# A change to a kernel

A Trainium2 kernel in raw Bass for eight cores. Each change is traced through the code before it is run; then its result is given, and at the end why.

## The kernel

This version passes the check below. Parts that the changes do not touch are left out, as marked.

~~~python
import concourse.bass as bass
from concourse import mybir
from contextlib import ExitStack
F32 = mybir.dt.float32
F32R = mybir.dt.float32r
U8 = mybir.dt.uint8
I32 = mybir.dt.int32
ALU = mybir.AluOpType
ACT = mybir.ActivationFunctionType
AX = mybir.AxisListType
CORES = 8
P = 128
SEQS, SEQ, D, DC = 64 // CORES, 64, 128, 96
TILES = SEQS * SEQ // P
# ... lines 15 to 19 left out
A0, F0, A1, F1, A2, F2, A3, F3 = PHASES = range(8)
ATTENTION = (A0, A1, A2, A3)
EXPERT = (F0, F1, F2, F3)
HEADS, DH = 16, 8
HP = HEADS // 2
# ... lines 25 to 27 left out
KEYS3 = 2 * SEQ
MASKED = 1e30
EXPERTS = {F0: 32, F1: 8, F2: 8, F3: 4}
TOP = {F0: 6, F1: 2, F2: 2, F3: 2}
SHARED = {F0: 1, F1: 2, F2: 1}
CHUNKS = {F0: 17, F1: 18, F2: 9}
ROUTED = {p: CHUNKS[p] - SHARED[p] for p in CHUNKS}
SPREADS = {F0: 16, F1: 8, F2: 8}
# ... lines 36 to 40 left out
ROUTER_AT = {F0: slice(0, 32), F1: slice(32, 40), F2: slice(40, 48), F3: slice(48, 52)}
# ... lines 42 to 46 left out
PIECES = {F0: 4, F1: 3, F2: 2}
START = {(A0, 0): 0, (A0, 1): 11, (A1, 0): 37, (A1, 1): 54, (A2, 0): 72.3, (A2, 1): 90.3, (A3, 0): 102.5, (A3, 1): 120,
         (F0, 0): 12, (F0, 1): 28, (F1, 0): 49, (F1, 1): 66, (F2, 0): 83.5, (F2, 1): 101, (F3, 0): 116.6, (F3, 1): 133}
LOOP = {(F0, 0): 17, (F0, 1): 34, (F1, 0): 51.6, (F1, 1): 69.6, (F2, 0): 90, (F2, 1): 107.5}
# ... lines 51 to 81 left out
def in_turn(*programs):
    at = [[next(program), i] for i, program in enumerate(programs)]
    while at:
        soonest = min(at)
        try:
            soonest[0] = next(programs[soonest[1]])
        except StopIteration:
            at.remove(soonest)
def build(nc, A, out):
    with ExitStack() as ctx:
        K = allocate(nc, ctx, A, out)
# ... lines 93 to 111 left out
ROUTE_STEPS = {F0: 33 - 4, F1: 18 - 2, F2: 19 - 2, F3: 24 - 2}
CA, CB, CC, CD = 4, 5, 6, 7
D_BANK, R_BANK = 2, 3
def allocate(nc, ctx, A, out):
    K = Kernel()
    K.A, K.out = A, out
    def sb(name, shape, dt=F32):
        return ctx.enter_context(nc.sbuf_tensor(name, shape, dt))
# ... lines 120 to 125 left out
    K.ln = {}
    for name, phases in (("attention", ATTENTION), ("expert", EXPERT)):
# ... lines 128 to 133 left out
        L.x_done = signal(f"{name}_x_done", per(TG, *ATTENTION) if A0 in phases else per(1, F0, F1, F2) | {F3: TG})
# ... lines 135 to 140 left out
    K.yT_a = sb("yT_attention", [P, GC])
    K.yT_f = [sb(f"yT_expert_{i}", [P, GC]) for i in range(2)]
    K.q_psum = signal("q_psum", {A0: 1, A1: 1, A2: 2})
    K.q_ready = signal("q_ready", {A0: 1, A1: 1, A2: 2})
    K.kbd_ready = signal("kbd_ready", per(TG, A0, A1))
    K.s_psum = signal("s_psum", per(TG, *ATTENTION))
    K.max_steps = signal("max_steps", {A0: TG, A1: 2 * TG, A2: TG, A3: 2 * TG})
    K.shift_ready = signal("shift_ready", per(TG, *ATTENTION))
    K.probs_ready = signal("probs_ready", per(TG, *ATTENTION))
    K.pT_psum = signal("pT_psum", per(TG, *ATTENTION))
    K.pT_ready = signal("pT_ready", per(TG, *ATTENTION))
    K.av_psum = signal("av_psum", per(TG, *ATTENTION))
    K.sum_steps = signal("sum_steps", per(TG, *ATTENTION))
    K.out_ready = signal("out_ready", per(TG, *ATTENTION))
    K.oT_psum = signal("oT_psum", per(TG, A1, A2, A3))
    K.oT_ready = signal("oT_ready", per(TG, A1, A2, A3))
    K.proj_psum = signal("proj_psum", per(TG, A1, A2, A3))
    K.bias_added = signal("bias_added", per(1, *ATTENTION) | {F3: 1})
    K.qkv_psum = signal("qkv_psum", {A3: TG})
    K.qk_raw = signal("qk_raw", {A3: TG})
    K.squares = signal("squares", {A3: TG})
    K.vlat_ready = signal("vlat_ready", {A3: TG})
    K.rms_steps = signal("rms_steps", {A3: 2 * TG})
    K.rms_ready = signal("rms_ready", {A3: TG})
    K.qk_normed = signal("qk_normed", {A3: TG})
    K.qkT_psum = signal("qkT_psum", {A3: 2})
    K.qkT_ready = signal("qkT_ready", {A3: 2})
    K.gu_psum = signal("gu_psum", CHUNKS | {F3: 2 * TG})
    K.th_ready = signal("th_ready", CHUNKS)
    K.gate_made = signal("gate_made", CHUNKS)
    K.prod_made = signal("prod_made", CHUNKS)
    K.hid_made = signal("hid_made", {F0: ROUTED[F0], F1: ROUTED[F1]})
    K.yc_made = signal("yc_made", {F2: ROUTED[F2]})
    K.c_psum = signal("c_psum", {p: SPREADS[p] // 2 for p in CHUNKS})
    K.c_ready = signal("c_ready", {p: SPREADS[p] // 2 for p in CHUNKS})
    K.down_done = signal("down_done", CHUNKS | {F3: E3})
    K.dt_ready = signal("dt_ready", per(1, *CHUNKS))
    K.outT_psum = signal("outT_psum", per(1, *CHUNKS))
    K.logits_psum = signal("logits_psum", per(1, *EXPERT))
    K.logits_ready = signal("logits_ready", {F0: 1})
    K.exp_ready = signal("exp_ready", per(1, F1, F2, F3))
    K.route_steps = signal("route_steps", ROUTE_STEPS)
    K.cw_psum = signal("cw_psum", per(1, *CHUNKS))
    K.cw_steps = signal("cw_steps", per(1, *CHUNKS))
    K.cwT_ready = signal("cwT_ready", per(1, *CHUNKS))
    K.hid_ready = signal("hid_ready", {F3: Q3})
    K.sq_ready = signal("sq_ready", {F3: TG})
    K.var_steps = signal("var_steps", {F3: TG})
    K.rinv_ready = signal("rinv_ready", {F3: TG})
    K.z_ready = signal("z_ready", {F3: TG})
    K.zT_psum = signal("zT_psum", {F3: Q3})
    K.mix_steps = signal("mix_steps", {F3: E3})
    K.onorm_steps = signal("onorm_steps", {F3: 2 * TG + 2})
    K.onorm_factors = signal("onorm_factors", {F3: 1})
    K.ctx_loaded = once("ctx_loaded")
    K.ctxT_loaded = once("ctxT_loaded")
    K.x_loaded = once("x_loaded")
    K.columns_loaded = once("columns_loaded")
    K.rows_loaded = once("rows_loaded")
    K.first_c_loaded = once("first_c_loaded")
    K.first_loaded = once("first_loaded")
    K.router_loaded = once("router_loaded")
    K.w_c_loaded = once("w_c_loaded")
    K.w_x_loaded = once("w_x_loaded")
    K.mask_loaded = once("mask_loaded")
    K.experts_loaded = {p: once(f"experts_loaded_{p}") for p in EXPERTS}
    K.stored = once("stored")
    K.ctx_steps = once("ctx_steps")
    K.ctx_factors = once("ctx_factors")
    K.ctxn_ready = once("ctxn_ready")
    K.cT_psum = once("cT_psum")
    K.cT_ready = once("cT_ready")
    K.const_steps = once("const_steps")
    K.padded = once("padded")
    K.gates_ready = once("gates_ready")
    K.rows_scaled = once("rows_scaled")
    K.fill = once("fill")
    K.sel_ready = once("sel_ready")
    K.sel_steps = once("sel_steps")
    K.maskbias = once("maskbias")
    K.k_psum, K.k_ready = once("k_psum"), once("k_ready")
    K.v_psum, K.v_ready = once("v_psum"), once("v_ready")
    K.k2_psum, K.k2_ready = once("k2_psum"), once("k2_ready")
    K.v2_psum, K.v2_ready = once("v2_psum"), once("v2_ready")
    K.k3_psum, K.k3_raw = once("k3_psum"), once("k3_raw")
    K.k3_steps, K.k3_factors, K.k3_normed = once("k3_steps"), once("k3_factors"), once("k3_normed")
    K.k3T_psum, K.k3_ready = once("k3T_psum"), once("k3_ready")
    K.v3_psum, K.v3_ready = once("v3_psum"), once("v3_ready")
    K.w3_steps = once("w3_steps")
    K.bias3_psum = once("bias3_psum")
    K.bias3_steps = once("bias3_steps")
    K.X = sb("X", [P, TILES, D])
    K.mask_words = sb("mask_words", [P, TILES, SEQ // 4], I32)
    K.mask = K.mask_words[:, :, :].bitcast(U8)
    K.ident = sb("ident", [P, P])
    K.cols = sb("cols", [P, N_COLUMNS])
    K.rows = sb("rows", [P, N_ROWS])
    K.router = sb("router", [P, 52])
    K.logit_bias3 = sb("logit_bias3", [P, E3])
    K.w_first = sb("w_first", [P, D])
    K.w_first_c = sb("w_first_c", [P, 2 * D])
    K.w_x = sb("w_x", [P, 14 * D])
    K.w_c = sb("w_c", [P, 12 * D])
    K.ctx = sb("ctx", [P, TILES, DC])
    K.ctxn = sb("ctxn", [P, TILES, DC])
    K.cT = {A0: sb("cT_first", [P, COLS]), A1: sb("ctxT", [P, COLS]), A3: sb("cT_last", [P, COLS])}
    K.cT[A2] = K.cT[A1]
    K.cstats = sb("cstats", [P, TILES, 6])
    K.cmv = sb("cmv", [P, TILES, 2])
    K.crstd = sb("crstd", [P, 2, TILES])
    K.minus_half = sb("minus_half", [P, 32])
# ... lines 252 to 254 left out
    K.sel = {F0: sb("sel_pairs", [P, 16, P], F32R), F1: sb("sel_ones", [P, 8, P], F32R)}
    K.sel[F2] = K.sel[F1]
    K.cwT = {F0: sb("cwT_32", [P, GC], F32R), F1: sb("cwT_8", [P, GC], F32R)}
    K.cwT[F2] = K.cwT[F1]
    K.diag = sb("diag", [P, HP])
    K.kT = {p: sb(f"kT_{p}", [P, TILES, 2, SEQ]) for p in (A0, A1)}
    K.vd_small = sb("vd_small", [P, 2, TILES * 2 * HP * 2 * (DH + 1)])
    K.vd = {p: K.vd_small[:, i, :].rearrange("p (t y j x) -> p t y j x", t=TILES, y=2, j=HP)
# ... lines 263 to 265 left out
    K.k3 = sb("k3", [P, TILES, 2, 2, SEQ])
# ... lines 267 to 269 left out
    raw1 = sb("raw1", [P, CHUNKS[F1] * 3 * P])
    at = CHUNKS[F2] * 3 * P
    K.raw = {F0: raw[:, :], F1: raw1[:, :], F2: raw[:, 0:at]}
# ... lines 273 to 276 left out
    K.work = sb("work", [P, 8192])
# ... lines 278 to 299 left out
class Views:
    def __init__(self):
        self.at = {}
    def take(self, place, *shape):
        n = 1
        for x in shape:
# ... lines 306 to 309 left out
        assert v.shape[1] == n, (at, n)
        names = " ".join("abcde"[:len(shape)])
        if len(shape) > 1:
            v = v.rearrange(f"p ({names}) -> p {names}", **{n: x for n, x in zip("abcde", shape)})
        return v
def carve(K, p):
    V = Views()
    a, w = K.attn, K.work
    if p in (A0, A1):
        V.pT = [V.take(a, HP, P) for _ in range(2)]
        V.kbd = [V.take(a, 2, HP, SEQ) for _ in range(2)]
        V.probs = [V.take(a, HEADS, SEQ) for _ in range(2)]
# ... lines 322 to 326 left out
    if p == A2:
# ... lines 328 to 331 left out
        V.probs = [V.take(a, PAIRS2, 2, SEQ) for _ in range(2)]
# ... lines 333 to 369 left out
def half(x):
    return slice(SEQ * x, SEQ * (x + 1))
# ... lines 372 to 379 left out
def sync_program(nc, sp, K):
# ... lines 381 to 383 left out
    def load_experts(p):
        J, n = CHUNKS[p], PIECES[p]
        for i in range(n):
            lo, hi = (x * J // n * 3 * P for x in (i, i + 1))
            sp.dma_start(K.raw[p][:, lo:hi], A[f"experts_{p}"][:, lo:hi]).then_inc(K.experts_loaded[p], 16)
# ... lines 389 to 393 left out
    sp.dma_start(K.rows[:, :], A["rows"].to_broadcast([P, N_ROWS])).then_inc(K.rows_loaded, 16)
# ... lines 395 to 400 left out
    for x in range(2):
        sp.dma_start(K.mask_words[half(x), :, :], mask[x:x + 1].to_broadcast([SEQ, TILES, SEQ // 4]))\
            .then_inc(K.mask_loaded, 16)
    load_experts(F1)
# ... lines 405 to 422 left out
def normed_vector(nc, dve, K, p, g):
# ... lines 424 to 436 left out
    dve.tensor_scalar(L.rstd[:, 0, :], L.mv[:, :, 1], a, b, ALU.mult, ALU.add).then_inc(steps.sem, steps.one())
# ... lines 438 to 443 left out
    if p == F3:
# ... lines 445 to 450 left out
        dve.tensor_scalar(w, w, EPS, None, ALU.add).then_inc(steps.sem, steps.one())
    steps.ended()
def power(nc, pool, K, out, source, ready):
    pool.tensor_tensor(out, source, K.minus_half[:, 0:source.shape[1]], ALU.pow).then_inc(ready, 1)
def normed_pool(nc, pool, K, p, g):
# ... lines 456 to 459 left out
    if p in K.bias_row:
# ... lines 461 to 464 left out
        pool.tensor_tensor(x, x, K.bias_row[p].unsqueeze(1).to_broadcast([P, TG, D]), ALU.add)\
# ... lines 466 to 470 left out
def turn_rows(nc, K, bank, source):
    for i in range(TG):
        last = nc.tensor.transpose(bank[:, i * P:(i + 1) * P], source[:, i, :], K.ident[:, :])
# ... lines 474 to 483 left out
def residual(nc, dve, K, p, g, i, t, src):
# ... lines 485 to 487 left out
    dve.scalar_tensor_tensor(out=K.X[:, t, :], in0=src, scalar=K.gates[:, p // 2:p // 2 + 1], in1=K.X[:, t, :],
                             op0=ALU.mult, op1=ALU.add).then_inc(L.x_done.sem, 1)
# ... lines 490 to 496 left out
def small_context_tensor(nc, pe, K, p, at):
    W, mm, i = K.w[p], nc.tensor.matmul, ATTENTION.index(p)
    k_bank, v_bank = ((1, 2), (3, 0))[i]
    if p == A0:
        yield at
        pe.wait_ge(K.const_steps, 3)
        pe.wait_ge(K.ctxn_ready, 1)
        for t in range(TILES):
            last = nc.tensor.transpose(K.bank[0][0:DC, t * P:(t + 1) * P], K.ctxn[:, t, :], K.ident[:, :])
# ... lines 506 to 520 left out
    for t in range(TILES):
        for y in range(2):
            for h in range(2):
                cols = slice((2 * t + y) * n, (2 * t + y + 1) * n)
                last = mm(K.bank[v_bank][half(h), cols], K.cT[p][:, t * P + y * SEQ:t * P + (y + 1) * SEQ],
                          w[:, :, h, :], start=True, stop=True)
    last.then_inc(K.v_psum, 1)
def small_context_scalar(nc, act, K, p, at):
# ... lines 529 to 546 left out
    act.wait_ge(K.fill, VD_FILLED)
# ... lines 548 to 552 left out
def keys_spread_pool(nc, pool, K, p, g, i):
# ... lines 554 to 560 left out
    for y in range(2):
        last = pool.tensor_tensor(V.kbd[i][:, y, :, :], K.kT[p][:, t, y, :].unsqueeze(1).to_broadcast([P, HP, SEQ]),
                                  K.diag[:, :].unsqueeze(2).to_broadcast([P, HP, SEQ]), ALU.mult)
    last.then_inc(K.kbd_ready.sem, 1)
S_SMALL = ((CA, CB), (CA, CB))
PT_SMALL = ((CC, CD), (CA, CB))
O_SMALL, OT_SMALL = (CC, CA), (CD, CB)
def small_tensor(nc, pe, K, p, g):
    V, W, L, at = K.v[p], K.w[p], K.ln[p], START[p, g]
    bank, mm = K.bank, nc.tensor.matmul
    def scores(i):
# ... lines 572 to 577 left out
        for y in range(2):
            for x in range(2):
                last = mm(bank[banks[x]][half(y), :], V.q[half(x), i * P + y * SEQ:i * P + (y + 1) * SEQ],
                          kbd[half(x), y, :], start=True, stop=True)
        last.then_inc(K.s_psum.sem, 1)
    def turned(i):
        pe.wait_ge(K.probs_ready.sem, K.probs_ready.value(p, g, i + 1))
        pr = V.probs[i].rearrange("p h k -> p (h k)")
        for j in range(HP):
            last = nc.tensor.transpose(bank[PT_SMALL[i][j // 4]][:, (j % 4) * P:(j % 4 + 1) * P],
                                       pr[:, j * P:(j + 1) * P], K.ident[:, :])
# ... lines 589 to 597 left out
    def output_turned(i):
        pe.wait_ge(K.out_ready.sem, K.out_ready.value(p, g, i + 1))
        nc.tensor.transpose(bank[OT_SMALL[i]][:, 0:P], V.out[:, i, :], K.ident[:, :]).then_inc(K.oT_psum.sem, 1)
# ... lines 601 to 640 left out
def small_scalar(nc, act, K, p, g):
# ... lines 642 to 646 left out
    def turned(i):
        act.wait_ge(K.pT_psum.sem, K.pT_psum.value(p, g, i + 1))
        lo, hi = PT_SMALL[i]
        act.activation(V.pT[i], K.ps[:, lo:hi + 1, :].rearrange("p b (j q) -> p (b j) q", q=P), ACT.Copy)\
# ... lines 651 to 674 left out
def small_vector(nc, dve, K, p, g):
    V, at = K.v[p], START[p, g]
    per_tile = K.max_steps.counts[p] // TG
    def scores_of(i):
        lo, hi = S_SMALL[i]
        return K.ps[:, lo:hi + 1, :].rearrange("p b (h k) -> p (b h) k", k=SEQ)
# ... lines 681 to 689 left out
    def shift(i):
        dve.wait_ge(K.max_steps.sem, K.max_steps.value(p, g, (i + 1) * per_tile))
        mxb = V.max[:, i, :].unsqueeze(2).to_broadcast([P, HEADS, SEQ])
# ... lines 693 to 697 left out
    def outputs(i):
# ... lines 699 to 702 left out
        dve.tensor_tensor(V.out[:, i, :].rearrange("p (h d) -> p h d", h=HEADS), o[:, :, 0:DH],
                          V.rsum[:, i].unsqueeze(2).to_broadcast([P, HEADS, DH]), ALU.mult).then_inc(K.out_ready.sem, 1)
# ... lines 705 to 727 left out
def l2_context_tensor(nc, pe, K):
# ... lines 729 to 737 left out
    for t in range(TILES):
        yield CONTEXT + PAIRS2 + t
        pe.wait_ge(K.k2_ready, t + 1)
        for y in range(2):
            for h in range(2):
                last = mm(K.bank[banks[t]][half(h), y * n:(y + 1) * n], c[:, t * P + y * SEQ:t * P + (y + 1) * SEQ],
# ... lines 744 to 759 left out
def l2_tensor(nc, pe, K, g):
# ... lines 761 to 768 left out
    def scores(i):
        tiled_first(nc, K, bank[S_L2[i][0]], V.q[half(0), 0, i * P:(i + 1) * P], K.k2[half(0), 0, 0:8])
        for j in range(PAIRS2):
            for h in range(2):
                for y in range(2):
                    tok = slice((TG * g + i) * P + y * SEQ, (TG * g + i) * P + (y + 1) * SEQ)
                    last = mm(bank[S_L2[i][h]][half(y), j * SEQ:(j + 1) * SEQ],
                              V.q[half(h), j, i * P + y * SEQ:i * P + (y + 1) * SEQ], K.k2[half(h), j, tok],
                              start=True, stop=True)
        last.then_inc(K.s_psum.sem, 1)
    def turned(i):
        pe.wait_ge(K.probs_ready.sem, K.probs_ready.value(p, g, i + 1))
        for j in range(PAIRS2):
            last = nc.tensor.transpose(bank[PT_L2[i]][:, j * P:(j + 1) * P],
                                       V.probs[i][:, j, :, :].rearrange("p h k -> p (h k)"), K.ident[:, :])
# ... lines 784 to 794 left out
    def output_turned(i):
        pe.wait_ge(K.out_ready.sem, K.out_ready.value(p, g, i + 1))
        for j in range(PAIRS2):
            last = nc.tensor.transpose(bank[OT_L2[i]][:, j * P:(j + 1) * P],
                                       V.out[:, i, j, :, :].rearrange("p h d -> p (h d)"), K.ident[:, :])
# ... lines 800 to 822 left out
    if g == 0:
        pe.wait_ge(K.v2_ready, TILES)
        pe.wait_ge(K.fill, FILLED)
# ... lines 826 to 870 left out
def l2_vector(nc, dve, K, g):
    p = A2
    V, at = K.v[p], START[p, g]
    def scores_of(i):
        lo, hi = S_L2[i]
        return K.ps[:, lo:hi + 1, 0:PAIRS2 * SEQ].rearrange("p h (j k) -> p h j k", k=SEQ)
# ... lines 877 to 879 left out
    def shift(i):
        dve.wait_ge(K.max_steps.sem, K.max_steps.value(p, g, i + 1))
        dve.tensor_tensor(V.probs[i].rearrange("p j h k -> p h j k"), scores_of(i),
                          V.max[:, i, :, :].unsqueeze(3).to_broadcast([P, 2, PAIRS2, SEQ]), ALU.subtract)\
            .then_inc(K.shift_ready.sem, 1)
    def outputs(i):
        dve.wait_ge(K.av_psum.sem, K.av_psum.value(p, g, i + 1))
        lo, hi = O_L2[i]
        o = K.ps[:, lo:hi + 1, 0:PAIRS2 * (DH2 + 1)].rearrange("p h (j d) -> p h j d", j=PAIRS2)
        dve.reciprocal(V.rsum[:, i], o[:, :, :, DH2]).then_inc(K.sum_steps.sem, 1)
        dve.wait_ge(K.sum_steps.sem, K.sum_steps.value(p, g, i + 1))
        dve.tensor_tensor(V.out[:, i].rearrange("p j h d -> p h j d"), o[:, :, :, 0:DH2],
                          V.rsum[:, i].unsqueeze(3).to_broadcast([P, 2, PAIRS2, DH2]), ALU.mult).then_inc(K.out_ready.sem, 1)
# ... lines 893 to 911 left out
def l3_context_tensor(nc, pe, K):
# ... lines 913 to 919 left out
    for t in range(TILES):
        for y in range(2):
            n = (2 * t + y) % 4
            last = mm(K.bank[(CC, CD)[t // 2]][half(0), n * D:(n + 1) * D], c[:, t * P + y * SEQ:t * P + (y + 1) * SEQ],
# ... lines 924 to 927 left out
    for t in range(TILES):
        last = nc.tensor.transpose(K.bank[CB][:, t * P:(t + 1) * P], K.v[A3].knormed[:, t, :], K.ident[:, :])
# ... lines 930 to 946 left out
def l3_context_vector(nc, dve, K):
# ... lines 948 to 950 left out
    dve.wait_ge(K.fill, FILLED)
    dve.tensor_scalar(K.mb[:, :, 0:SEQ], K.mask, 1.0, MASKED, ALU.subtract, ALU.mult).then_inc(K.maskbias, 1)
    yield at + 1.5
    dve.wait_ge(K.k3_raw, 2)
    dve.tensor_reduce(V.kss, V.ksq.rearrange("p t (h d) -> p (t h) d", h=2), axis=AX.X, op=ALU.add).then_inc(K.k3_steps, 1)
# ... lines 956 to 959 left out
    dve.tensor_tensor(V.knormed.rearrange("p t (h d) -> p (t h) d", h=2), V.kraw.rearrange("p t (h d) -> p (t h) d", h=2),
                      V.krms.unsqueeze(2).to_broadcast([P, 2 * TILES, DH2]), ALU.mult).then_inc(K.k3_normed, 1)
# ... lines 962 to 969 left out
def l3_tensor(nc, pe, K, g):
# ... lines 971 to 973 left out
    def projected(i):
        b = bank[QKV_L3[i]]
        mm(b[:, 0:2 * D], K.yT_a[:, i * P:(i + 1) * P], W["qk"], start=True, stop=True)
        for y in range(2):
            last = mm(b[half(1), (2 + y) * D:(3 + y) * D], K.yT_a[:, i * P + y * SEQ:i * P + (y + 1) * SEQ], W["v"],
                      start=True, stop=True)
        last.then_inc(K.qkv_psum.sem, 1)
    def scores(i):
        t = TG * g + i
        tiled_first(nc, K, bank[S_L3[i][0]], V.q[half(0), i * P:(i + 1) * P], K.k3[half(0), t, 0, 0, 0:8])
        for y in range(2):
            for h in range(2):
                last = mm(bank[S_L3[i][h]][half(y), 0:KEYS3], V.q[half(h), i * P + y * SEQ:i * P + (y + 1) * SEQ],
                          K.k3[half(h), t, y, :, :].rearrange("p c k -> p (c k)"), start=True, stop=True)
        last.then_inc(K.s_psum.sem, 1)
    def turned(i):
        pe.wait_ge(K.probs_ready.sem, K.probs_ready.value(p, g, i + 1))
        for h in range(2):
            last = nc.tensor.transpose(bank[PT_L3[i]][:, h * P:(h + 1) * P], V.probs[i][:, h, :], K.ident[:, :])
# ... lines 993 to 1001 left out
    def output_turned(i):
        pe.wait_ge(K.out_ready.sem, K.out_ready.value(p, g, i + 1))
        nc.tensor.transpose(bank[OT_L3[i]][:, 0:P], V.out[:, i].rearrange("p h d -> p (h d)"), K.ident[:, :])\
# ... lines 1005 to 1020 left out
    for x in range(2):
        for i in range(TG):
            last = nc.tensor.transpose(bank[(CC, CD)[x]][:, i * P:(i + 1) * P], V.normed[:, x, i, :], K.ident[:, :])
# ... lines 1024 to 1036 left out
    if g == 0:
        pe.wait_ge(K.v3_ready, 1)
        pe.wait_ge(K.fill, FILLED)
# ... lines 1040 to 1104 left out
def l3_vector(nc, dve, K, g):
    p = A3
    V, at = K.v[p], START[p, g]
    def square_means(i):
        dve.wait_ge(K.squares.sem, K.squares.value(p, g, i + 1))
        steps = Steps(K.rms_steps, p, g, 2 * i)
        dve.tensor_reduce(V.ss[:, i, :], V.sq[:, i, :, :].rearrange("p c (h d) -> p (c h) d", h=2), axis=AX.X,
                          op=ALU.add).then_inc(steps.sem, steps.one())
        dve.wait_ge(steps.sem, steps.value())
        dve.tensor_scalar(V.ss[:, i, :], V.ss[:, i, :], 1.0 / DH2, 1e-16, ALU.mult, ALU.max).then_inc(steps.sem, steps.one())
    def rms_normed(i):
        dve.wait_ge(K.rms_ready.sem, K.rms_ready.value(p, g, i + 1))
        dve.wait_ge(K.qk_raw.sem, K.qk_raw.value(p, g, i + 1))
        dve.tensor_tensor(V.normed[:, :, i, :].rearrange("p c (h d) -> p c h d", h=2),
                          V.raw[:, i, :, :].rearrange("p c (h d) -> p c h d", h=2),
                          V.rms[:, i, :].rearrange("p (c h) -> p c h", c=2).unsqueeze(3).to_broadcast([P, 2, 2, DH2]),
                          ALU.mult).then_inc(K.qk_normed.sem, 1)
    def shift(i):
        steps = Steps(K.max_steps, p, g, 2 * i)
        lo, hi = S_L3[i]
# ... lines 1125 to 1127 left out
        dve.tensor_tensor(pr, K.ps[:, lo:hi + 1, 0:KEYS3], K.mb[:, TG * g + i, :].unsqueeze(1).to_broadcast([P, 2, KEYS3]),
                          ALU.add).then_inc(steps.sem, steps.one())
# ... lines 1130 to 1134 left out
        dve.tensor_tensor(pr, pr, mx.unsqueeze(2).to_broadcast([P, 2, KEYS3]), ALU.subtract).then_inc(K.shift_ready.sem, 1)
    def outputs(i):
# ... lines 1137 to 1140 left out
        dve.tensor_tensor(V.out[:, i], o[:, :, 0:DH2], V.rsum[:, i].unsqueeze(2).to_broadcast([P, 2, DH2]),
# ... lines 1142 to 1160 left out
def expert_of(p, j):
    r = j - SHARED[p]
    return r // 2 if p == F1 else r
# ... lines 1164 to 1169 left out
def down_at(p, g, j):
    L, J = LOOP[p, g], CHUNKS[p]
# ... lines 1172 to 1174 left out
def spread_at(p, g, r):
    first, each = {F0: (5.0, 0.35), F1: (4.5, 0.6), F2: (-0.6, 0.5)}[p]
# ... lines 1177 to 1185 left out
def experts_front_tensor(nc, pe, K, p, g):
# ... lines 1187 to 1205 left out
    for i in range(TG):
        last = nc.tensor.transpose(r_bank[0:cw.shape[2], i * P:(i + 1) * P], cw[:, i, :], K.ident[:, :])
    last.then_inc(K.cw_psum.sem, 1)
    if p == F0 and g == 0:
        pe.wait_ge(K.sel_ready, 2)
    for k in range(SPREADS[p] // 2):
# ... lines 1212 to 1216 left out
        for x in range(2):
            last = mm(r_bank[:, x * GC:(x + 1) * GC], K.sel[p][:, 2 * k + x, :], K.cwT[p][:, :], start=True, stop=True)
# ... lines 1219 to 1236 left out
def experts_down_tensor(nc, pe, K, p, g):
    V, L, J, SH = K.v[p], K.ln[p], CHUNKS[p], SHARED[p]
# ... lines 1239 to 1251 left out
    for i in range(TG):
        last = nc.tensor.transpose(d_bank[:, i * P:(i + 1) * P], V.dt[:, i * P:(i + 1) * P], K.ident[:, :])
# ... lines 1254 to 1278 left out
def experts_scalar(nc, act, K, p, g):
    V, J = K.v[p], CHUNKS[p]
# ... lines 1281 to 1310 left out
def experts_vector(nc, dve, K, p, g):
    V, L, J = K.v[p], K.ln[p], CHUNKS[p]
    for j in range(J):
# ... lines 1314 to 1317 left out
        dve.scalar_tensor_tensor(out=V.gate[n % 2], in0=V.th[n % 2], scalar=1.0, in1=bank[:, 0:GC], op0=ALU.add,
# ... lines 1319 to 1329 left out
    dve.tensor_tensor(x, K.bank[D_BANK][:, 0:GC], x, ALU.add).then_inc(L.x_done.sem, 1)
R1_STEPS = {F1: 5, F2: 3, F3: 4}
ROUTE_PARTS = {F0: 8, F1: 3, F2: 1, F3: 1}
def route_views(K, p):
# ... lines 1334 to 1337 left out
    def take(*shape):
        nonlocal at
        n = 1
        for x in shape:
# ... lines 1342 to 1344 left out
        assert at <= tile.shape[1]
        if len(shape) > 1:
            v = v.rearrange("p (a b) -> p a b", a=shape[0])
# ... lines 1348 to 1354 left out
    R.best, R.tmp, R.d, R.e, R.sel, R.cw = (take(TG, n) for n in (8, E, E, E, E, E))
# ... lines 1356 to 1361 left out
def top_marks(nc, dve, R, steps, out, values, threshold, E):
    thr = threshold.to_broadcast([P, TG, E])
    dve.tensor_tensor(out, values, thr, ALU.is_gt).then_inc(steps.sem, steps.one())
    dve.tensor_tensor(flat(R.equal, E), values, thr, ALU.is_equal).then_inc(steps.sem, steps.one())
    dve.wait_ge(steps.sem, steps.value())
    dve.tensor_reduce(R.n, out, axis=AX.X, op=ALU.add).then_inc(steps.sem, steps.one())
def top_ranks(nc, dve, R, steps, E):
    one_row = "p t e -> p (t e)"
    dve.tensor_tensor_scan(flat(R.rank, E).rearrange(one_row), R.resets[E].rearrange(one_row),
                           flat(R.equal, E).rearrange(one_row), 0.0, ALU.mult, ALU.add).then_inc(steps.sem, steps.one())
    dve.wait_ge(steps.sem, steps.value())
def top_pick(nc, dve, R, steps, out, E, k):
    tmp = R.tmp[:, :, 0:E]
    dve.tensor_tensor(tmp, flat(R.rank, E), R.n.to_broadcast([P, TG, E]), ALU.add).then_inc(steps.sem, steps.one())
    dve.wait_ge(steps.sem, steps.value())
    dve.scalar_tensor_tensor(out=tmp, in0=tmp, scalar=float(k), in1=flat(R.equal, E), op0=ALU.is_le,
                             op1=ALU.mult).then_inc(steps.sem, steps.one())
    dve.wait_ge(steps.sem, steps.value())
    dve.tensor_tensor(out, out, tmp, ALU.add).then_inc(steps.sem, steps.one())
    dve.wait_ge(steps.sem, steps.value())
def best8(nc, dve, R, steps, values):
    dve.wait_ge(steps.sem, steps.value())
    dve.tensor_copy(R.touch, values[:, :, 0:1]).then_inc(steps.sem, steps.one())
    for t in range(TG):
        dve.max(R.best[:, t, :], values[:, t, :]).then_inc(steps.sem, steps.one())
    dve.wait_ge(steps.sem, steps.value())
def route_first(nc, dve, K, p, g, steps, bank):
    R = route_views(K, p)
    if p == F0:
        return
    dve.wait_ge(K.logits_psum.sem, K.logits_psum.value(p, g, 1))
    n = EXPERTS[p]
    lg = bank[:, 0:TG * n].rearrange("p (t e) -> p t e", t=TG)
    if p == F1:
        dve.tensor_tensor(R.score, lg, K.ebias1.unsqueeze(1).to_broadcast([P, TG, 8]), ALU.add).then_inc(steps.sem, steps.one())
        best8(nc, dve, R, steps, R.score)
        dve.tensor_tensor(R.d, R.score, R.best[:, :, 0:1].to_broadcast([P, TG, 8]), ALU.subtract).then_inc(steps.sem, steps.one())
    elif p == F2:
        dve.tensor_copy(R.score, lg).then_inc(steps.sem, steps.one())
        dve.wait_ge(steps.sem, steps.value())
        dve.tensor_reduce(R.sum, R.score, axis=AX.X, op=ALU.max).then_inc(steps.sem, steps.one())
        dve.wait_ge(steps.sem, steps.value())
        dve.tensor_tensor(R.d, R.score, R.sum.to_broadcast([P, TG, 8]), ALU.subtract).then_inc(steps.sem, steps.one())
    else:
        L = K.ln[F3]
        dve.wait_ge(L.factors.sem, L.factors.value(p, g, 2))
        r2 = L.rstd[:, 3, :].unsqueeze(2)
        dve.tensor_tensor(R.tmp[:, :, 0:4], lg, r2.to_broadcast([P, TG, 4]), ALU.mult).then_inc(steps.sem, steps.one())
        dve.wait_ge(steps.sem, steps.value())
        dve.tensor_tensor(R.score[:, :, 0:4], R.tmp[:, :, 0:4], K.logit_bias3[:, :].unsqueeze(1).to_broadcast([P, TG, 4]),
                          ALU.add).then_inc(steps.sem, steps.one())
        dve.wait_ge(steps.sem, steps.value())
        dve.tensor_reduce(R.sum, R.score, axis=AX.X, op=ALU.max).then_inc(steps.sem, steps.one())
        dve.wait_ge(steps.sem, steps.value())
        dve.tensor_tensor(R.d, R.score, R.sum.to_broadcast([P, TG, 8]), ALU.subtract).then_inc(steps.sem, steps.one())
    assert steps.n == R1_STEPS[p]
def route_second(nc, dve, K, p, g, steps, part):
    R = route_views(K, p)
    E, k = R.E, TOP[p]
    def over_sum(out, values, extra, scale):
        dve.tensor_reduce(R.sum, values, axis=AX.X, op=ALU.add).then_inc(steps.sem, steps.one())
        dve.wait_ge(steps.sem, steps.value())
        if extra:
            dve.tensor_scalar(R.sum, R.sum, extra, None, ALU.add).then_inc(steps.sem, steps.one())
            dve.wait_ge(steps.sem, steps.value())
        dve.reciprocal(R.inv, R.sum).then_inc(steps.sem, steps.one())
        dve.wait_ge(steps.sem, steps.value())
        dve.scalar_tensor_tensor(out=out, in0=values, scalar=scale, in1=R.inv.to_broadcast([P, TG, E]),
                                 op0=ALU.mult, op1=ALU.mult).then_inc(steps.sem, steps.one())
    if p == F0 and part == 0:
        dve.wait_ge(K.logits_ready.sem, K.logits_ready.value(p, g, 1))
        dve.tensor_scalar(R.score, R.score, 0.5, 0.5, ALU.mult, ALU.add).then_inc(steps.sem, steps.one())
        dve.wait_ge(steps.sem, steps.value())
        dve.tensor_tensor(R.biased, R.score, K.ebias0.unsqueeze(1).to_broadcast([P, TG, 32]), ALU.add).then_inc(steps.sem, steps.one())
        dve.wait_ge(steps.sem, steps.value())
        dve.tensor_reduce(R.group.rearrange("p t g -> p (t g)"), R.biased.rearrange("p t (g e) -> p (t g) e", e=4),
                          axis=AX.X, op=ALU.max).then_inc(steps.sem, steps.one())
    elif p == F0 and part == 1:
        best8(nc, dve, R, steps, R.group)
        top_marks(nc, dve, R, steps, R.gsel, R.group, R.best[:, :, 3:4], 8)
    elif p == F0 and part == 2:
        top_ranks(nc, dve, R, steps, 8)
        top_pick(nc, dve, R, steps, R.gsel, 8, 4)
    elif p == F0 and part == 3:
        dve.tensor_tensor(R.masked.rearrange("p t (g e) -> p (t g) e", e=4), R.biased.rearrange("p t (g e) -> p (t g) e", e=4),
                          R.gsel.rearrange("p t g -> p (t g)").unsqueeze(2).to_broadcast([P, TG * 8, 4]),
                          ALU.mult).then_inc(steps.sem, steps.one())
        best8(nc, dve, R, steps, R.masked)
    elif p == F0 and part == 4:
        top_marks(nc, dve, R, steps, R.sel, R.masked, R.best[:, :, k - 1:k], 32)
    elif p == F0 and part == 5:
        top_ranks(nc, dve, R, steps, 32)
    elif p == F0 and part == 6:
        top_pick(nc, dve, R, steps, R.sel, 32, k)
        dve.tensor_tensor(R.d, R.score, R.sel, ALU.mult).then_inc(steps.sem, steps.one())
    elif p == F0:
        dve.wait_ge(steps.sem, steps.value())
        over_sum(R.cw, R.d, 1e-20, 2.5)
    elif p == F1 and part == 0:
        top_marks(nc, dve, R, steps, R.sel, R.score, R.best[:, :, k - 1:k], 8)
    elif p == F1 and part == 1:
        top_ranks(nc, dve, R, steps, 8)
        top_pick(nc, dve, R, steps, R.sel, 8, k)
    elif p == F1:
        dve.wait_ge(K.exp_ready.sem, K.exp_ready.value(p, g, 1))
        dve.tensor_tensor(R.tmp, R.e, R.sel, ALU.mult).then_inc(steps.sem, steps.one())
        dve.wait_ge(steps.sem, steps.value())
        over_sum(R.cw, R.tmp, 0.0, 1.0)
    else:
        dve.wait_ge(K.exp_ready.sem, K.exp_ready.value(p, g, 1))
        over_sum(R.masked, R.e, 0.0, 1.0)
        best8(nc, dve, R, steps, R.masked)
        top_marks(nc, dve, R, steps, R.sel, R.masked, R.best[:, :, k - 1:k], 8)
        top_ranks(nc, dve, R, steps, 8)
        top_pick(nc, dve, R, steps, R.sel, 8, k)
        if p == F2:
            dve.tensor_tensor(R.cw, R.masked, R.sel, ALU.mult).then_inc(steps.sem, steps.one())
        else:
            dve.tensor_tensor(R.biased, R.masked, R.sel, ALU.mult).then_inc(steps.sem, steps.one())
            dve.wait_ge(steps.sem, steps.value())
            over_sum(K.v[p].cw, R.biased, 1e-8, 1.0)
    if part == ROUTE_PARTS[p] - 1:
        steps.ended()
def experts_front_vector(nc, dve, K, p, g):
# ... lines 1486 to 1491 stand in the diff
    parts = ROUTE_PARTS[p]
    over = spread_at(p, g, 0) - 1.0 - (at + 2.9)
    for part in range(parts):
        yield at + 2.9 + over * part / parts
        route_second(nc, dve, K, p, g, steps, part)
    yield spread_at(p, g, 0) - 0.5
    E = 32 if p == F0 else 8
    cwT = K.cwT[p]
    dve.wait_ge(K.cw_psum.sem, K.cw_psum.value(p, g, 1))
    dve.tensor_copy(cwT[0:E, :], r_bank[0:E, 0:GC]).then_inc(K.cw_steps.sem, 1)
    dve.wait_ge(K.cw_steps.sem, K.cw_steps.value(p, g, 1))
    dve.tensor_tensor(cwT[32:32 + E, :], r_bank[0:E, 0:GC], cwT[0:E, :].bitcast(F32), ALU.subtract)\
        .then_inc(K.cwT_ready.sem, 1)
H3_BANKS, T3_BANKS, D3_BANKS = ((0, 1), (D_BANK, R_BANK)), (1, D_BANK), (R_BANK, 0)
W3_PREPARED = 4
def hidden3(K, i, e):
    return K.bank[H3_BANKS[i][e // 2]][:, (e % 2) * HID3:(e % 2 + 1) * HID3]
def l3_experts_tensor(nc, pe, K, g):
    p = F3
    V, L, at, yT = K.v[p], K.ln[p], START[p, g], K.yT_f[turn(p, g) % 2]
    mm, bank = nc.tensor.matmul, K.bank
    def up(i):
        for x in range(2):
            mm(bank[H3_BANKS[i][x]], yT[:, i * P:(i + 1) * P],
               K.w1[:, 2 * x:2 * x + 2, :].rearrange("p e h -> p (e h)"), start=True, stop=True).then_inc(K.gu_psum.sem, 1)
    if g == 0:
        yield at + 0.5
        pe.wait_ge(K.c_ready.sem, K.c_ready.ended(F2, 1))
        pe.wait_ge(K.w3_steps, W3_PREPARED)
        mm(bank[R_BANK][:, 0:E3], K.rn_b[:, :], K.rcol[F3], start=True, stop=True).then_inc(K.bias3_psum, 1)
    yield at + 1.8
    if g:
        pe.wait_ge(L.x_done.sem, L.x_done.ended(F3, 0))
    else:
        pe.wait_ge(K.bias3_steps, 2)
    pe.wait_ge(L.y_ready.sem, L.y_ready.value(p, g, 1))
    turn_rows(nc, K, bank[R_BANK], L.yt).then_inc(L.yT_psum.sem, 1)
    yield at + 2.4
    pe.wait_ge(L.yT_ready.sem, L.yT_ready.value(p, g, 1))
    if g == 0:
        pe.wait_ge(K.prod_made.sem, K.prod_made.ended(F2, 1))
    for i in range(TG):
        last = mm(bank[R_BANK][:, i * E3:(i + 1) * E3], yT[:, i * P:(i + 1) * P], K.rcol[p], start=True, stop=True)
    last.then_inc(K.logits_psum.sem, 1)
    up(0)
    yield at + 3.3
    if g == 0:
        pe.wait_ge(L.x_done.sem, L.x_done.ended(F2, 1))
    pe.wait_ge(K.route_steps.sem, K.route_steps.value(p, g, 1))
    up(1)
    for q in range(Q3 + 2):
        if q < Q3:
            yield at + 6.8 + 0.5 * q
            if q == 0:
                pe.wait_ge(K.z_ready.sem, K.z_ready.value(p, g, TG))
            if q >= 2:
                pe.wait_ge(K.hid_ready.sem, K.hid_ready.value(p, g, q - 1))
            for i in range(TG):
                last = nc.tensor.transpose(bank[T3_BANKS[q % 2]][:, i * P:(i + 1) * P], V.z[:, i, q * P:(q + 1) * P],
                                           K.ident[:, :])
            last.then_inc(K.zT_psum.sem, 1)
        if q >= 3 and q % 2:
            e = (q - 3) // 2
            yield at + 6.85 + 0.5 * q
# ... lines 1556 to 1588 left out
def l3_experts_prepare(nc, dve, K):
# ... lines 1590 to 1592 left out
    dve.tensor_reduce(K.wmean[:, :], w1, axis=AX.X, op=ALU.add).then_inc(K.w3_steps, 1)
# ... lines 1594 to 1598 left out
    dve.tensor_tensor(w1, w1, K.wmean[:, :].unsqueeze(2).to_broadcast([P, E3, HID3]), ALU.subtract).then_inc(K.w3_steps, 1)
    yield 76.6
    dve.tensor_copy(K.rn_b[:, :], K.col["rn_b"].to_broadcast([P, P])).then_inc(K.w3_steps, 1)
def l3_experts_vector(nc, dve, K, g):
# ... lines 1603 to 1605 left out
    def variance(i):
        dve.wait_ge(K.sq_ready.sem, K.sq_ready.value(p, g, i + 1))
        dve.tensor_scalar(V.var[:, i, :], V.ss[:, i, :], 1.0 / HID3, EPS, ALU.mult, ALU.add)\
# ... lines 1609 to 1615 left out
    def mix(e):
# ... lines 1617 to 1619 left out
        for i in range(TG):
# ... lines 1621 to 1623 left out
            else:
                last = dve.scalar_tensor_tensor(out=V.mixed[:, i, :], in0=out, scalar=c, in1=V.mixed[:, i, :],
                                                op0=ALU.mult, op1=ALU.add)
        last.then_inc(K.mix_steps.sem, 1)
    if g == 0:
        yield at + 0.8
        dve.wait_ge(K.bias3_psum, 1)
        dve.tensor_copy(K.logit_bias3[:, :], K.bank[R_BANK][:, 0:E3]).then_inc(K.bias3_steps, 1)
        dve.tensor_scalar(K.rcol[F3], K.rcol[F3], K.col["rn_g"], None, ALU.mult).then_inc(K.bias3_steps, 1)
    yield at + 3.0
    route_first(nc, dve, K, p, g, steps, K.bank[R_BANK])
    yield at + 3.9
    variance(0)
    yield at + 4.8
    normed(0)
    yield at + 5.0
    variance(1)
    yield at + 5.9
    normed(1)
    yield at + 6.4
    route_second(nc, dve, K, p, g, steps, 0)
    for e in range(E3):
        yield at + 9.0 + e
        if e == 0:
            dve.wait_ge(steps.sem, steps.value())
        mix(e)
    yield at + 12.4
    dve.wait_ge(K.mix_steps.sem, K.mix_steps.value(p, g, E3))
    o = Steps(K.onorm_steps, p, g)
    for i in range(TG):
        dve.bn_stats(V.ostats[:, i, :], V.mixed[:, i, :]).then_inc(o.sem, o.one())
    dve.wait_ge(o.sem, o.value())
    for i in range(TG):
        dve.bn_aggr(V.omv[:, i, :], V.ostats[:, i, :]).then_inc(o.sem, o.one())
    dve.wait_ge(o.sem, o.value())
    dve.tensor_scalar(V.orstd[:, 0, :], V.omv[:, :, 1], 1.0, EPS, ALU.mult, ALU.add).then_inc(o.sem, o.one())
    for i in range(TG):
        last = dve.scalar_tensor_tensor(out=V.onorm[:, i, :], in0=V.mixed[:, i, :], scalar=V.omv[:, i, 0:1],
                                        in1=K.row["on_g"], op0=ALU.subtract, op1=ALU.mult)
    last.then_inc(o.sem, o.one())
    o.ended()
    yield at + 13.8
    dve.wait_ge(o.sem, o.value())
    dve.wait_ge(K.bias_added.sem, K.bias_added.value(p, g, 1))
    dve.wait_ge(K.onorm_factors.sem, K.onorm_factors.value(p, g, 1))
    for i, t in enumerate(tiles(g)):
        dve.scalar_tensor_tensor(out=K.X[:, t, :], in0=V.onorm[:, i, :], scalar=V.orstd[:, 1, i:i + 1], in1=K.X[:, t, :],
                                 op0=ALU.mult, op1=ALU.add).then_inc(L.x_done.sem, 1)
def l3_experts_pool(nc, pool, K, g):
    p = F3
    V, at = K.v[p], START[p, g]
    for i in range(TG):
        yield at + (4.2, 5.3)[i]
        pool.wait_ge(K.var_steps.sem, K.var_steps.value(p, g, i + 1))
        power(nc, pool, K, V.rinv[:, i, :], V.var[:, i, :], K.rinv_ready.sem)
    yield at + 13
    pool.wait_ge(K.onorm_steps.sem, K.onorm_steps.value(p, g, 2 * TG + 1))
    power(nc, pool, K, V.orstd[:, 1, :], V.orstd[:, 0, :], K.onorm_factors.sem)
VD_FILLED, FILLED = 3, 8
def constants_pool(nc, pool, K):
    yield -20
    pool.memset(K.ident[:, :], 0.0).then_inc(K.const_steps, 1)
    pool.memset(K.minus_half[:, :], -0.5).then_inc(K.const_steps, 1)
    pool.wait_ge(K.const_steps, 2)
    pool.affine_select(out=K.ident[:, :], in_=K.ident[:, :], compare_op=ALU.not_equal, fill=1.0, base=0,
                       pattern=[[-1, P]], channel_multiplier=1).then_inc(K.const_steps, 1)
    yield -10
# ... lines 1691 to 1697 stand in the diff
        for p in (A0, A1):
            last = pool.memset(K.vd[p][half(h), :, :, :, h * (DH + 1) + DH].rearrange("p t y j -> p (t y) j"), 1.0)
    last.then_inc(K.fill, 1)
    yield -6
    for y in range(2):
        dg = K.diag[half(y), :]
        pool.affine_select(out=dg, in_=dg, compare_op=ALU.is_ge, fill=0.0, base=0,
                           pattern=[[-DH, HP]], channel_multiplier=1).then_inc(K.fill, 1)
    pool.wait_ge(K.fill, 5)
    for y in range(2):
        dg = K.diag[half(y), :]
        pool.affine_select(out=dg, in_=dg, compare_op=ALU.is_ge, fill=0.0, base=DH - 1,
                           pattern=[[DH, HP]], channel_multiplier=-1).then_inc(K.fill, 1)
    pool.wait_ge(K.fill, 7)
    yield 7
# ... lines 1713 to 1744 stand in the diff
    dve.wait_ge(K.ctx_loaded, 16)
    for t in range(TILES):
        dve.bn_stats(K.cstats[:, t, :], K.ctx[:, t, :]).then_inc(steps.sem, steps.one())
    dve.wait_ge(steps.sem, steps.value())
    for t in range(TILES):
        dve.bn_aggr(K.cmv[:, t, :], K.cstats[:, t, :]).then_inc(steps.sem, steps.one())
    dve.wait_ge(steps.sem, steps.value())
    dve.tensor_scalar(K.crstd[:, 0, :], K.cmv[:, :, 1], 1.0, EPS, ALU.mult, ALU.add).then_inc(steps.sem, steps.one())
    yield -7
    dve.wait_ge(K.ctx_factors, 1)
    for t in range(TILES):
        last = dve.tensor_scalar(K.ctxn[:, t, :], K.ctx[:, t, :], K.cmv[:, t, 0:1], K.crstd[:, 1, t:t + 1],
                                 ALU.subtract, ALU.mult)
    last.then_inc(K.ctxn_ready, 1)
def padded_vector(nc, dve, K):
# ... lines 1760 to 1765 stand in the diff
    for p in ATTENTION:
        row = K.bias_row[p]
        dve.tensor_scalar(row, row, K.gates[:, p // 2:p // 2 + 1], None, ALU.mult)
    out = K.rows[:, 4 * D:6 * D]
    dve.tensor_scalar(out, out, K.gates[:, 7:8], None, ALU.mult).then_inc(K.rows_scaled, 1)
def gates_scalar(nc, act, K):
    yield 2.8
    act.wait_ge(K.rows_loaded, 16)
# ... lines 1774 to 1780 stand in the diff
            *(experts_pool(nc, pool, K, p, g) for p in E for g in G), *(l3_experts_pool(nc, pool, K, g) for g in G))
def scalar_program(nc, act, K):
    E, G = (F0, F1, F2), range(GROUPS)
    in_turn(small_context_scalar(nc, act, K, A0, -6), gates_scalar(nc, act, K), small_context_scalar(nc, act, K, A1, 5),
            *(small_scalar(nc, act, K, p, g) for p in (A0, A1) for g in G),
            l2_context_scalar(nc, act, K), *(l2_scalar(nc, act, K, g) for g in G),
            l3_context_scalar(nc, act, K), *(l3_scalar(nc, act, K, g) for g in G),
            *(experts_front_scalar(nc, act, K, p, g) for p in E for g in G),
# ... lines 1789 to 1795 stand in the diff
            l3_context_vector(nc, dve, K), *(l3_vector(nc, dve, K, g) for g in G),
            *(experts_front_vector(nc, dve, K, p, g) for p in E for g in G),
            *(experts_vector(nc, dve, K, p, g) for p in E for g in G),
            l3_experts_prepare(nc, dve, K), *(l3_experts_vector(nc, dve, K, g) for g in G))
def tensor_program(nc, pe, K):
    E, G = (F0, F1, F2), range(GROUPS)
    in_turn(small_context_tensor(nc, pe, K, A0, -6), small_context_tensor(nc, pe, K, A1, 5),
            *(small_tensor(nc, pe, K, p, g) for p in (A0, A1) for g in G),
            l2_context_tensor(nc, pe, K), *(l2_tensor(nc, pe, K, g) for g in G),
            l3_context_tensor(nc, pe, K), *(l3_tensor(nc, pe, K, g) for g in G),
            *(experts_front_tensor(nc, pe, K, p, g) for p in E for g in G),
            *(experts_up_tensor(nc, pe, K, p, g) for p in E for g in G),
            *(experts_down_tensor(nc, pe, K, p, g) for p in E for g in G), *(l3_experts_tensor(nc, pe, K, g) for g in G))
def kernel(**inputs):
    import numpy as np
    import concourse.bacc as bacc
    from concourse.bass_utils import run_bass_kernel_spmd
    I = {n: np.asarray(a) for n, a in inputs.items()}
    cat = np.concatenate
    def tall(a):
        a = a.reshape(a.shape[0], -1)
        return a if a.shape[0] == P else cat([a, np.zeros((P - a.shape[0], a.shape[1]), a.dtype)])
    def by_chunk(gate, up, down):
        return np.stack([gate, up, down], 1).transpose(2, 0, 1, 3).reshape(P, -1)
    def pairs(w):
        e, i, h = w.shape
        return w.reshape(e // 2, 2 * i, h).transpose(0, 2, 1)
    def halves(w):
        e, h, n = w.shape
        return w.reshape(e, h, n // P, P).transpose(0, 2, 1, 3).reshape(-1, h, P)
    gu, dn = I["L0_ffn_experts_gate_up"], I["L0_ffn_experts_down"]
    n = dn.shape[2]
    shared = {
        "experts_1": by_chunk(cat([I["L0_ffn_shared_gate_w"].T[None], pairs(gu[:, :n])]),
                              cat([I["L0_ffn_shared_up_w"].T[None], pairs(gu[:, n:])]),
                              cat([I["L0_ffn_shared_down_w"].T[None], pairs(dn.transpose(0, 2, 1)).transpose(0, 2, 1)])),
        "experts_3": by_chunk(cat([halves(I["L1_ffn_sw1"]), halves(I["L1_ffn_w1"])]),
                              cat([halves(I["L1_ffn_sw3"]), halves(I["L1_ffn_w3"])]),
                              cat([I["L1_ffn_sw2"].reshape(-1, P, D), I["L1_ffn_w2"].reshape(-1, P, D)])),
        "experts_5": by_chunk(cat([I["L2_ffn_w1s"], I["L2_ffn_w1"]]), cat([I["L2_ffn_w3s"], I["L2_ffn_w3"]]),
                              cat([I["L2_ffn_w2s"], I["L2_ffn_w2"]])),
        "experts_up_3": I["L3_ffn_w1"].transpose(1, 0, 2),
        "experts_down_3": I["L3_ffn_w2"].reshape(Q3, P, D).transpose(1, 0, 2),
        "router": cat([I["L0_ffn_gate_weight"], I["L1_ffn_router_w"], I["L2_ffn_gate_w"], I["L3_ffn_router_w"]]).T,
        "w_first": I["L0_xattn_q_w"],
        "w_first_c": cat([I["L0_xattn_k_w"], I["L0_xattn_v_w"]], 1),
        "w_x": cat([I["L1_xattn_Wq"], I["L1_xattn_Wo"], I["L2_xattn_Wq"],
                    I["L2_xattn_Wo"].reshape(PAIRS2, P, D).transpose(1, 0, 2).reshape(P, -1),
                    I["L3_xattn_Wlkv"][D:].T, I["L3_xattn_Wq"].T, I["L3_xattn_Wlkv"][:D].T, I["L3_xattn_Wo"].T], 1),
        "w_c": cat([I["L1_xattn_Wk"], I["L1_xattn_Wv"], I["L2_xattn_Wk"], I["L2_xattn_Wv"], I["L3_xattn_Wkv"].T], 1),
        "columns": cat([tall(I[f"L0_xattn_{n}"]) for n in COLUMNS[:6]] + [tall(I[f"L1_xattn_{n}"]) for n in COLUMNS[6:9]]
                       + [tall(I[f"L3_xattn_{n}"]) for n in COLUMNS[9:13]] + [tall(I[f"L3_ffn_{n}"]) for n in COLUMNS[13:15]]
                       + [tall(cat([I[f"L3_xattn_{n}"]] * 2)) for n in COLUMNS[15:17]]
                       + [I[f"L3_ffn_{n}"].reshape(Q3, P).T for n in ("ln_g", "ln_b")], 1),
        "rows": cat([I["L0_xattn_v_b"], I["L1_xattn_bo"], I["L2_xattn_bo"], I["L3_xattn_bo"], I["L3_ffn_on_g"],
                     I["L3_ffn_on_b"], I["L0_ffn_e_score_correction_bias"], I["L1_ffn_experts_bias"], I["g_xattn"],
                     I["g_ffn"]])[None],
    }
    maps = []
    for c in range(CORES):
        own = slice(c * SEQS, (c + 1) * SEQS)
        ctx = I["ctx_768"][own].reshape(TILES, P, DC)
        maps.append(shared | {
            "x": I["x"][own].reshape(TILES, P, D).transpose(1, 0, 2), "ctx": ctx.transpose(1, 0, 2),
            "ctxT": ctx.reshape(COLS, DC).T,
# ... lines 1861 to 1864 left out
    args = {n[3:]: nc.dram_tensor(n, a.shape, mybir.dt.from_np(a.dtype), kind="ExternalInput").ap()
            for n, a in maps[0].items()}
    out = nc.dram_tensor("out", (SEQS, SEQ, D), F32, kind="ExternalOutput").ap()
# ... lines 1868 to 1870 left out
~~~

## The check

Each version is built for the chip and then run in the instruction-level simulator with its race detector on. The run must end, and the outputs must be finite and agree with the reference within bounds. A version can fail by a data race, a semaphore race, a deadlock, NaN or inf, wrong values, a read of memory that it has not written, or a refusal by the build. The simulator fills memory that was never written with NaN and refuses most reads of bytes that still belong to an earlier tile.

## Change 1, to the kernel above

~~~diff
--- before.py
+++ after.py
@@ -1486,6 +1486,8 @@
     at = START[p, g]
     steps = Steps(K.route_steps, p, g)
     r_bank = K.bank[R_BANK]
+    if p == F0 and g == 0:
+        dve.wait_ge(K.sel_steps, 2)
     if p != F0:
         yield at + 2.7
         route_first(nc, dve, K, p, g, steps, r_bank)
@@ -1691,7 +1693,6 @@
     pool.wait_ge(K.ctx_steps, 2 * TILES + 1)
     power(nc, pool, K, K.crstd[:, 1, :], K.crstd[:, 0, :], K.ctx_factors)
     yield -8
-    pool.memset(K.vd_small[:, :, :], 0.0).then_inc(K.fill, 1)
     pool.memset(K.diag[:, :], 1.0).then_inc(K.fill, 1)
     pool.wait_ge(K.fill, 2)
     for h in range(2):
@@ -1713,32 +1714,23 @@
     pool.memset(K.vd[A2][:, :, :, :, DH2].rearrange("p t y j -> p (t y) j"), 1.0)
     pool.memset(K.vd[A3][:, :, :, :, DH2].rearrange("p t y h -> p (t y) h"), 1.0)
     pool.memset(K.mb[:, :, SEQ:KEYS3], 0.0).then_inc(K.fill, 1)
-def selectors_pool(nc, pool, K):
-    yield 2
-    raws = {F0: K.work[:, 0:16 * P].rearrange("p (a n) -> p a n", a=16),
-            F1: K.work[:, 16 * P:24 * P].rearrange("p (a n) -> p a n", a=8)}
-    pool.memset(K.work[:, 0:24 * P], 0.0).then_inc(K.sel_steps, 1)
-    pool.memset(K.cwT[F1][:, :].bitcast(F32), 0.0)
-    pool.memset(K.cwT[F0][:, :].bitcast(F32), 0.0)
+def resets_pool(nc, pool, K):
+    yield 3
     R = route_views(K, F0)
     for ones in R.resets.values():
         pool.memset(ones, 1.0)
     pool.memset(K.score3[:, :, :], -MASKED).then_inc(K.sel_steps, 1)
-    pool.wait_ge(K.sel_steps, 2)
+    pool.wait_ge(K.sel_steps, 1)
     for ones in R.resets.values():
         last = pool.memset(ones[:, :, 0:1], 0.0)
     last.then_inc(K.sel_steps, 1)
-    pool.wait_ge(K.sel_steps, 3)
-    for lo in (0, 32):
-        v = raws[F0][lo:lo + 32].rearrange("p a (m i) -> p a m i", m=2)
-        pool.affine_select(out=v, in_=v, compare_op=ALU.not_equal, fill=1.0, base=0,
-                           pattern=[[-2, 16], [-1, 2], [0, SEQ]], channel_multiplier=1).then_inc(K.sel_steps, 1)
-        v = raws[F1][lo:lo + 32]
-        pool.affine_select(out=v, in_=v, compare_op=ALU.not_equal, fill=1.0, base=0,
-                           pattern=[[-1, 8], [0, P]], channel_multiplier=1).then_inc(K.sel_steps, 1)
-    pool.wait_ge(K.sel_steps, 7)
-    for p in (F0, F1):
-        pool.tensor_copy(K.sel[p][:, :, :], raws[p]).then_inc(K.sel_ready, 1)
+def selectors_vector(nc, dve, K):
+    yield 5.7
+    dve.wait_ge(K.const_steps, 3)
+    for p, n in ((F0, 32), (F1, 8)):
+        out = K.sel[p][:, :, :].rearrange("p a m -> p (a m)").rearrange("p (e i) -> p e i", e=n)
+        high, low = (K.ident[:, x:x + n].unsqueeze(2).to_broadcast([P, n, out.shape[2]]) for x in (0, 32))
+        dve.tensor_tensor(out, high, low, ALU.add).then_inc(K.sel_ready, 1)
 def context_normed_vector(nc, dve, K):
     steps = Once(K.ctx_steps)
     yield -12
@@ -1760,6 +1752,9 @@
     yield -20
     for tile in (K.w_first_c, K.cT[A0], K.cT[A1], K.cT[A3], K.w_c):
         dve.memset(tile[DC:P, :], 0.0).then_inc(K.padded, 1)
+    dve.memset(K.vd_small[:, :, :], 0.0).then_inc(K.fill, 1)
+    for p in (F1, F0):
+        dve.memset(K.cwT[p][:, :].bitcast(F32), 0.0)
 def rows_scaled_vector(nc, dve, K):
     yield 3.5
     dve.wait_ge(K.gates_ready, 1)
@@ -1774,7 +1769,7 @@
     act.activation(K.gates, K.gates, ACT.Tanh).then_inc(K.gates_ready, 1)
 def pool_program(nc, pool, K):
     E, G = (F0, F1, F2), range(GROUPS)
-    in_turn(constants_pool(nc, pool, K), selectors_pool(nc, pool, K),
+    in_turn(constants_pool(nc, pool, K), resets_pool(nc, pool, K),
             *(normed_pool(nc, pool, K, p, g) for p in PHASES for g in G),
             *(keys_spread_pool(nc, pool, K, p, g, i) for p in (A0, A1) for g in G for i in range(TG)),
             l3_context_pool(nc, pool, K), *(l3_pool(nc, pool, K, g) for g in G),
@@ -1789,7 +1784,7 @@
             *(experts_scalar(nc, act, K, p, g) for p in E for g in G), *(l3_experts_scalar(nc, act, K, g) for g in G))
 def vector_program(nc, dve, K):
     E, G = (F0, F1, F2), range(GROUPS)
-    in_turn(padded_vector(nc, dve, K), context_normed_vector(nc, dve, K), rows_scaled_vector(nc, dve, K),
+    in_turn(padded_vector(nc, dve, K), context_normed_vector(nc, dve, K), rows_scaled_vector(nc, dve, K), selectors_vector(nc, dve, K),
             *(normed_vector(nc, dve, K, p, g) for p in PHASES for g in G),
             *(small_vector(nc, dve, K, p, g) for p in (A0, A1) for g in G),
             *(l2_vector(nc, dve, K, g) for g in G),
~~~

### Trace

1. The diff, in order.
 - `experts_front_vector`: adds `dve.wait_ge(K.sel_steps, 2)` for F0, g 0, above the first `yield`.
 - `constants_pool`: drops the Pool memset of `K.vd_small`, which was one increment of `fill`.
 - `selectors_pool` becomes `resets_pool`, at 3 instead of 2: resets and `score3` only, `sel_steps` now ending at 2; scratch in `K.work`, the affine selects and the `cwT` memsets go.
 - `selectors_vector` (new, 5.7): two DVE adds build `K.sel` from `K.ident`, with `sel_ready` twice.
 - `padded_vector`: DVE memsets of `vd_small` (`fill` +1) and of both `cwT` tiles.
 - `pool_program` and `vector_program`: the lists name the new generators.

2. Selector values. For F0, `out` is [128, 32, 64]: flat column 128a + 64m + i is e = 2a + m with 64 columns each. `high` is `K.ident[:, 0:32]` and `low` is `K.ident[:, 32:64]`, each broadcast to [128, 32, 64]. Partition 0 gets 1 at e 0, partition 17 at e 17 (a 8, m 1), partition 63 at e 31; partitions 64 and up get 0. The old pattern `[[-2, 16], [-1, 2], [0, SEQ]]` from partitions 0 and 32 marked the same places. For F1, `out` is [128, 8, 128] with columns 0:8 and 32:40, so partitions e and 32 + e are marked, as before. The values agree. Both inputs start at partition 0 in SBUF, so the two-input quadrant hazard in the Trainium skill's VectorE page does not arise. `const_steps` 3 comes from the Pool affine select that finishes `ident`, and the add waits for it.

3. `sel_ready` count. Two adds give 2, and PE has `pe.wait_ge(K.sel_ready, 2)` before the first F0 spread. F1 and F2 spreads follow it on the same queue. The count is met if DVE gets that far.

4. `fill` count. DVE adds 1 for `vd_small` and Pool adds 1 for `diag`; `pool.wait_ge(K.fill, 2)` needs both, since every later increment stands behind that wait on Pool. The columns of ones then give 3 = `VD_FILLED`, two selects give 5, two more 7, and the last memset 8 = `FILLED`. Do the ones get erased by a late zero? No: the wait for 2 puts the DVE zeroing first. It does mean that Pool now depends on a DVE instruction at -20.

5. `cwT`. The zeros come from DVE with no increment of their own. The later `tensor_copy` into `cwT[0:E, :]` is also DVE, and between them `context_normed_vector` waits on `ctx_steps` values raised by DVE instructions issued after the memsets. The queue is strict FIFO by the Trainium skill's PSUM page, and PE reads `K.cwT` behind increments on still later DVE instructions. No hole appears here.

6. `resets_pool`. The memsets of 1.0 come first, `score3` raises `sel_steps` to 1, Pool waits for 1, and the last zero memset raises it to 2. So the new wait for 2 asks for exactly the final value. Whether a left-out line waits on a higher value of `sel_steps` cannot be seen and is not used.

7. Where does the new wait land in the DVE stream? `in_turn` begins with `at = [[next(program), i] for i, program in enumerate(programs)]`. That runs every generator up to its first `yield` before the loop picks any time. In `experts_front_vector`, for F0 the code before the first `yield` is `at`, `steps`, `r_bank`, then the new wait; `if p != F0` is skipped, and the first `yield at + 2.9 + ...` is inside the part loop. So the wait is issued during priming, not near time 14.9.

8. What stands before it on DVE? The listed generators ahead of it are primed first. `context_normed_vector` makes `Once(K.ctx_steps)` and stops at `yield -12`; its `bn_stats`, `bn_aggr` and `tensor_scalar` come after. The new memsets in `padded_vector` follow `yield -20`. `selectors_vector` stops at `yield 5.7`. None of these DVE instructions is issued in priming. The DVE queue therefore holds `wait_ge(K.sel_steps, 2)` ahead of the `vd_small` memset and of every `ctx_steps` increment.

9. Can Pool still raise `sel_steps` to 2? Pool order by time: `constants_pool` at -20, -10, -8 and -6, next yielding 7; `resets_pool` at 3. `resets_pool` issues nothing before `yield 3`. So its memsets follow the whole stretch of `constants_pool` up to `pool.wait_ge(K.fill, 7)`. That stretch has `pool.wait_ge(K.ctx_steps, 2 * TILES + 1)`. TILES is 8 * 64 // 128 = 4, so the value is 9: four `bn_stats`, four `bn_aggr`, one `tensor_scalar`, all on DVE.

10. The cycle. DVE: `sel_steps` is 0, needs 2, blocked. Pool: ident and `minus_half` run, then `ctx_steps` is 0, needs 9, blocked. The 9 increments sit behind the DVE wait, and the two `sel_steps` increments sit behind the Pool wait. A second edge closes the same loop: Pool's wait for `fill` 2 needs the DVE `vd_small` memset, also behind the DVE wait.

11. Could another engine break it? `sel_steps` is raised in the printed code only by `resets_pool`, and `ctx_steps` is built by `Steps` from DVE in `context_normed_vector`. The loads on the sync queue feed `ctx_loaded` but cannot raise either. ACT and PE would only stall behind these two.

12. Weighing. Selector values, counts, `fill` order and `cwT` zeros all close. The added wait is hoisted by the priming `next` to the front of the DVE queue, where it faces a Pool queue that itself needs DVE. This holds on every schedule and is met at the very start, before any output. The forecast is a deadlock.

Verdict before the run: it deadlocks (chance of passing: 3 in 100).

### Result

The version deadlocked.

~~~text
DeadlockException: Deadlock detected!
simulate(): machine quiescent with 38 timeline(s) still parked — deadlock:
  core 0 I-1007: parked on SemWait { wait: SyncWait { sync_type: semaphore, id: 191, ant_name: Some("sel_steps"), wait_mode: sem_ge_imm, wait_value: Some(2), wait_reg: None }, receive_overhead_ns: 7 }
[cut]
~~~

## Trying a fix

Steps 7 to 10 found it: I-1007 on core 0, parked for `sel_steps` at 2, is the added DVE wait, hoisted by priming. The message is cut after it. The wait must follow a `yield` yet precede `top_ranks`; the top of part 0 does both.

~~~diff
--- before.py
+++ after.py
@@ -1487,6 +1487,4 @@
     steps = Steps(K.route_steps, p, g)
     r_bank = K.bank[R_BANK]
-    if p == F0 and g == 0:
-        dve.wait_ge(K.sel_steps, 2)
     if p != F0:
         yield at + 2.7
@@ -1496,4 +1494,6 @@
     for part in range(parts):
         yield at + 2.9 + over * part / parts
+        if p == F0 and g == 0 and part == 0:
+            dve.wait_ge(K.sel_steps, 2)
         route_second(nc, dve, K, p, g, steps, part)
     yield spread_at(p, g, 0) - 0.5
~~~

The wait now enters the DVE stream at 14.9, behind the `vd_small` memset at -20, the nine `ctx_steps` increments and the selector adds at 5.7. Pool reaches `resets_pool` at 3 and raises `sel_steps` to 2. The wait still precedes the first `top_ranks`, and later phases follow it on DVE. The remaining risk is a left-out reader that needed the old zeroed `K.work` or a race that the deadlock hid; both seem unlikely. Chance of passing: 88 in 100.

The patched version passed the check.

The run confirms that the version ends, with no deadlock or race and with values in bounds; the patched version was not run on a chip. It cures the fault and keeps every part of the change. The wait stands at part 0, though the first printed reader of the resets is `top_ranks` in part 2. The top of part 2 would also do by the code, untested.

## Why change 1 failed

`in_turn` fixes queue order by the yielded times only for code behind a generator's first `yield`; code above it enters its engine's queue during priming, ahead of all timed work. The rule comes from the code. Before the change no printed DVE line waited for `sel_steps`, so none of them could block on it in priming, and the `vd_small` zeros came from Pool itself. A chip would hang too: the Trainium skill's page on hangs lists unsatisfiable semaphore waits as a cause (not run).

The trace in hindsight. The forecast was right, and steps 7 to 10 decided it. Recounted: `ctx_steps` 9, `sel_steps` 2, `fill` 2, 3, 5, 7 and 8, and the 14.9 start all hold. Step 11 has one false detail: the code builds the `ctx_steps` counter with `Once`, as step 8 says, not with `Steps`; the increments are DVE's all the same, so its conclusion stands. Step 8 speaks only of the printed generators; the heads of several others are left out, though the parked wait agrees. The printed part of the message names only the wait for `sel_steps` 2, and no engine; that the wait is DVE's, and the Pool side of the cycle, are read from the code. The patched version supports steps 2 to 6, since it keeps the new selectors, the DVE zeroing and the counts unchanged.

To carry over. When a wait is added to a generator that a scheduler primes with `next`, check whether it stands before the first `yield` on the path taken; if so it is issued ahead of all timed work on that engine, and the increments that it waits for must not depend on that work.
